# A change to a kernel

A Trainium2 kernel in Tile for eight cores. Each change is traced through the code before it is run; then its result is given, and at the end why.

## The inputs

From the reference program:

~~~python
kernel_name = 'mk_adaln_d1_jaxref_r8_61d2ea'
~~~

The reference program's inputs, by name, type and shape, before any split over the cores:

~~~text
L0_attn_x: bfloat16 [4, 512, 128]
L0_attn_Wd_q_w: bfloat16 [128, 64]
L0_attn_Wd_q_b: bfloat16 [64]
L0_attn_Wu_q_w: bfloat16 [64, 128]
L0_attn_Wu_q_b: bfloat16 [128]
L0_attn_Wq_r_w: bfloat16 [64, 128]
L0_attn_Wq_r_b: bfloat16 [128]
L0_attn_Wk_r_w: bfloat16 [128, 128]
L0_attn_Wk_r_b: bfloat16 [128]
L0_attn_Wd_kv_w: bfloat16 [128, 64]
L0_attn_Wd_kv_b: bfloat16 [64]
L0_attn_Wu_k_w: bfloat16 [64, 128]
L0_attn_Wu_k_b: bfloat16 [128]
L0_attn_Wu_v_w: bfloat16 [64, 128]
L0_attn_Wu_v_b: bfloat16 [128]
L0_attn_Wo_w: bfloat16 [128, 128]
L0_attn_Wo_b: bfloat16 [128]
L0_ffn_Wg: bfloat16 [128, 8]
L0_ffn_W1: bfloat16 [8, 128, 512]
L0_ffn_b1: bfloat16 [8, 512]
L0_ffn_W2: bfloat16 [8, 512, 128]
L0_ffn_b2: bfloat16 [8, 128]
L0_c: bfloat16 [4, 128]
L0_wmod: bfloat16 [128, 768]
~~~

## The kernel

This version passes the check below. Parts that the changes do not touch are left out, as marked.

~~~python
from contextlib import ExitStack
import numpy as np
import concourse.bass as bass
from concourse import mybir
F32, BF, F16, I32 = mybir.dt.float32, mybir.dt.bfloat16, mybir.dt.float16, mybir.dt.int32
ALU = mybir.AluOpType
ACT = mybir.ActivationFunctionType
AX = mybir.AxisListType
GROUP = [list(range(8))]
D, S, NQ, H, HD, E, FF = 128, 512, 256, 16, 8, 8, 512
TOPK = 512
NT = 64
SLACK = 0.125
SAFE = 80.0
BIAS_MM = {1, 4, 7, 10, 13}
WARM1, WARM2 = 9, 0
def input_shard_spec():
    return {"L0_attn_x": (("core_a", "core_b"), None, None), "L0_c": (("core_a", "core_b"), None)}
def _consts():
    import ml_dtypes
    p = np.arange(128)
    hb = (p[:, None] // 8 == p[None, :] // 8).astype(float)
    oz = np.zeros((128, 4, 32))
    for r in range(4):
        oz[:, r, 8 * r : 8 * r + 8] = 1
# ... lines 26 to 33 stand in the diff
    rope = np.stack([cs - 1, cs - 1, -sn, sn])
    rope = rope.astype(np.float32)
    rope = np.ascontiguousarray(rope.reshape(4, 2, 128, 2).transpose(0, 1, 3, 2)).reshape(4, S)
    sel = np.zeros((4, 32))
    sel[0, 0] = sel[1, 1] = sel[2, 0] = sel[3, 1] = 1
    iota = np.repeat(np.arange(1, NT + 1)[:, None], 16, 1).reshape(1, -1)
    iota = np.broadcast_to(iota, (128, NT * 16)).astype(ml_dtypes.bfloat16)
    return c16, c32, rope, sel.astype(np.float16), iota
def kernel(tc, ins, outs):
    nc = tc.nc
    pe, act, dve, pool, sp = nc.tensor, nc.scalar, nc.vector, nc.gpsimd, nc.sync
    A = {k[len("L0_") :]: v for k, v in ins.items()}
    out = outs[0]
    c16_h, c32_h, rope_h, sel_h, iota_h = _consts()
    c16_d = nc.inline_tensor(c16_h, name="k_c16")
    c32_d = nc.inline_tensor(c32_h, name="k_c32")
    rope_d = nc.inline_tensor(rope_h, name="k_rope")
    sel_d = nc.inline_tensor(sel_h, name="k_sel")
    iota_d = nc.inline_tensor(iota_h, name="k_iota")
    row = lambda ap: ap[:].rearrange("(o n) -> o n", o=1)
    with ExitStack() as es:
        sb = es.enter_context(tc.sbuf_pool(name="sb", bufs=1))
        def T(shape, dt, name):
# ... lines 57 to 85 stand in the diff
        sp.dma_start(out=wkr[:], in_=A["attn_Wk_r_w"][:, :])
        wq2 = T([64, 2, 128], BF, "wq2")
# ... lines 88 to 99 stand in the diff
        sp.dma_start(out=sel[:], in_=sel_d[:, :])
        wo = T([128, 128], BF, "wo")
        sp.dma_start(out=wo[:], in_=A["attn_Wo_w"][:, :])
        bo = T([1, 128], BF, "bo")
        sp.dma_start(out=bo[:], in_=row(A["attn_Wo_b"]))
        w1 = T([128, E, FF], BF, "w1")
        w2 = T([128, E, 4, 128], BF, "w2")
        for i in range(2):
            e = slice(4 * i, 4 * i + 4)
# ... lines 109 to 115 stand in the diff
        wg = T([128, E], BF, "wg")
        sp.dma_start(out=wg[:], in_=A["ffn_Wg"][:, :])
        b2 = T([E, 128], BF, "b2")
        sp.dma_start(out=b2[:], in_=A["ffn_b2"][:, :])
        iota = T([128, NT, 16], BF, "iota")
        sp.dma_start(out=iota[:].rearrange("p a b -> p (a b)"), in_=iota_d[:, :])
        pid_pe = nc.tensor.partition_id()
        off_pe = nc.tensor.snap((pid_pe % 2) * NQ)
        pid_pool = nc.gpsimd.partition_id()
        off_pool = nc.gpsimd.snap((pid_pool % 2) * NQ)
        nhalf_pool = nc.gpsimd.snap((pid_pool % 2) * 2)
        xof = T([128, 2, 128], F32, "xof")
        ones16 = T([128, 128], F16, "ones16")
        dve.memset(ones16[:], 1.0)
        eps = T([128, 1], F32, "eps")
        dve.memset(eps[:], 1e-5)
        onesb = T([128, 256], BF, "onesb")
        dve.memset(onesb[:], 1.0)
        brw = T([128, 3, 128], BF, "brw")
        dve.memset(brw[:, 0, :], 1.0078125 / TOPK / NT)
# ... lines 136 to 143 stand in the diff
        QM0 = T([32, NQ], F16, "QM0")
        modc = T([128, 4], F32, "modc")
        gab = T([128, 2, 128], F16, "gab")
        wog = T([128, 128], F16, "wog")
        bog = T([1, 128], F16, "bog")
# ... lines 149 to 164 stand in the diff
        ropeq = T([4, NQ], F32, "ropeq")
        scc = T([128, 128], F16, "scc")
        hT = T([128, S], F16, "hT")
# ... lines 168 to 177 stand in the diff
        first = set()
        def scores(g):
            us, sc = groups[g], SC(g)
            for t in range(2):
                for i, (h, half) in enumerate(us):
                    j, r = h // 4, h % 4
                    kt = 2 * half + t
# ... lines 185 to 217 stand in the diff
            agg(0)
            dve.bn_stats(st[:, 2, :], xt[:, 2, :])
            agg(1)
            dve.bn_stats(st[:, 3, :], xt[:, 3, :])
            agg(2)
            dve.tensor_copy(ccf[:], ccol[:])
            agg(3)
            dve.tensor_scalar(sce[:], sce[:], 1.0, None, ALU.add)
            lnv = T([128, 4], F32, "lnv")
            act.activation(lnv[:], mv[:, :, 1], ACT.Ln, bias=eps[:], scale=1.0)
# ... lines 228 to 361 stand in the diff
                dve.tensor_copy(gr[:], aux[:, 0:256])
                pool.tensor_scalar(gs[:], gr[:], 0.0, 2.0, ALU.is_ge, ALU.mult)
                pool.tensor_scalar(gs[:], gs[:], -1.0, None, ALU.add)
# ... lines 365 to 370 stand in the diff
                pool.tensor_tensor(wog[:], wo[:], gab[:, 0, :], ALU.mult)
                pool.tensor_tensor(bog[:], bof[:], gab[0:1, 0, :], ALU.mult)
            def fold_b1():
                pe.matmul(aux[:, 0:32], lhsT=b1r[:], rhs=ident[0:32, 0:32], start=True, stop=True, **MM)
                dve.tensor_copy(b1c[:], aux[:, 0:32])
            def fold_w2(e):
# ... lines 377 to 401 stand in the diff
                    qall = s3.tile([128, NQ], F16, name="qall")
                    dve.tensor_tensor(qall[:], QM[:, 0, :], QM[:, 1, :], ALU.add)
                    dve.tensor_tensor(qall[:], qall[:], QM[:, 2, :], ALU.add)
                    dve.tensor_tensor(qall[:], qall[:], QM[:, 3, :], ALU.add)
                    vt = s3.tile([128, 4, 128], F16, name="vt")
                    for n in range(4):
                        vzn = vz[:, n].rearrange("p h m -> p (h m)")
                        vzv = bass.AP(vzn.tensor, vzn.offset, [list(vzn.ap[0]), [128, 4], [40, 4], [1, 8]])
                        dve.tensor_copy(vt[:, n, :].rearrange("p (j r d) -> p j r d", j=4, r=4), vzv)
                    hcol = s3.tile([128, 1], F32, name="hcol")
                    mx = s3.tile([128, 2], F32, name="mx")
                    mh = s3.tile([128, 2, 128], BF, name="mh")
# ... lines 414 to 419 stand in the diff
                        for qt in range(2):
                            pe.matmul(sps, lhsT=qh[:, 128 * qt : 128 * qt + 128], rhs=KT[:], start=True, stop=True, **MM)
                            dve.reduce_max(mx[:, qt : qt + 1], sps, axis=AX.X)
                            dve.tensor_scalar(mh[:, qt, :], ident[:], mx[:, qt : qt + 1], -1.0, ALU.mult, ALU.mult)
                        for kt in range(4):
                            for qt in range(2):
                                q = slice(128 * qt, 128 * qt + 128)
                                pe.matmul(sc3[:, q], lhsT=KT[:, 128 * kt : 128 * kt + 128], rhs=qh[:, q], start=True, stop=False, **MM)
                                pe.matmul(sc3[:, q], lhsT=ones16[:], rhs=mh[:, qt, :], start=False, stop=True, **MM)
                            act.activation(pt3[:], sc3, ACT.Exp, scale=1.0 / 12)
                            pe.matmul(num3, lhsT=vt[:, kt, :], rhs=pt3[:], start=kt == 0, stop=kt == 3, **MM)
# ... lines 431 to 455 stand in the diff
            warm(WARM1)
        with tc.psum_pool(name="p4", bufs=1) as p4:
            HP = lambda shape, dt=F32: p4.tile(shape, dt, name="hp", bufs=3)
            MS = lambda shape: p4.tile(shape, F32, name="ms", bufs=1)
            ypb = [p4.tile([128, 512], F32, name=f"yp{i}") for i in range(4)]
            yp = lambda e, n: ypb[(0, 0, 1, 1, 2, 2, 3, 0)[e]][:, 256 * ((0, 1, 0, 1, 0, 1, 0, 0)[e]) + 128 * n : 256 * ((0, 1, 0, 1, 0, 1, 0, 0)[e]) + 128 * n + 128]
            st2 = T([128, 2, 6], F32, "st2")
            mv2 = T([128, 2, 2], F32, "mv2")
            for n in range(2):
                dve.bn_stats(st2[:, n, :], x1[:, n, :])
            for n in range(2):
                dve.bn_aggr(mv2[:, n, :], st2[:, n, :])
            ln2 = T([128, 2], F32, "ln2")
            act.activation(ln2[:], mv2[:, :, 1], ACT.Ln, bias=eps[:], scale=1.0)
            rs2 = T([128, 2], F32, "rs2")
            act.activation(rs2[:], ln2[:], ACT.Exp, scale=-0.5)
            xn2 = T([128, 2, 128], F16, "xn2")
            h2 = T([128, NQ], F16, "h2")
            wm = MS([128, 256])
            warm(WARM2, wm)
            h2p = [HP([128, 128]) for _ in range(2)]
            lgp = HP([128, 2, E])
            for n in range(2):
                dve.tensor_scalar(xn2[:, n, :], x1[:, n, :], mv2[:, n, 0:1], rs2[:, n : n + 1], ALU.subtract, ALU.mult)
                pe.matmul(h2p[n][:], lhsT=xn2[:, n, :], rhs=ident[:], start=True, stop=True, **MM)
            warm(2, wm)
            for n in range(2):
                q = slice(128 * n, 128 * n + 128)
                dve.tensor_scalar(h2[:, q], h2p[n][:], modc[:, 3:4], modc[:, 2:3], ALU.mult, ALU.add)
                pe.matmul(lgp[:, n, :], lhsT=h2[:, q], rhs=wg[:], start=True, stop=True, **MM)
            lg = T([128, E, 2], F32, "lg")
            dve.tensor_copy(lg[:], lgp[:].rearrange("p n e -> p e n"))
            lx = T([128, 8, 2], F32, "lx")
            with tc.collective(replica_groups=GROUP, shared_outs=[lx[:]], sems=1) as cc:
                (recv,) = cc.sems
                cc.remote_dma_broadcast_einops(lx[:], lg[:], remote_sem=recv, rearrange="R p S n -> S p R n")
                cc.wait_inc(recv, 16, acquire=[lx[:]])
            gt = T([128, E, 2], F32, "gt")
            mk = T([128, 8, 2], F32, "mk")
            msk = T([128, 8, 2], F32, "msk")
            rr = [T([128, 16], F32, f"rr{i}") for i in range(3)]
            db = [T([128, 16], BF, f"db{i}") for i in range(3)]
            nn = [T([128, 1], F32, f"nn{i}") for i in range(3)]
            lxf = lx[:].rearrange("p r n -> p (r n)")
            def bracket():
                pn = T([128, 2], BF, "pn")
                scrap = T([128, 16], F32, "scrap")
                dve.tensor_scalar(scrap[:], lxf, 1e-20, 0.0, ALU.max, ALU.add, accum_out=pn[:, 0:1])
                dve.tensor_scalar(scrap[:], lxf, 0.0, 0.0, ALU.min, ALU.add, accum_out=pn[:, 1:2])
                br = MS([128, 2])
                pe.matmul(br[:, 0:1], lhsT=brw[:, 0, :], rhs=pn[:, 0:1], start=True, stop=False, **MM)
                pe.matmul(br[:, 0:1], lhsT=brw[:, 1, :], rhs=pn[:, 1:2], start=False, stop=True, **MM)
                pe.matmul(br[:, 1:2], lhsT=brw[:, 2, :], rhs=pn[:, 1:2], start=True, stop=True, **MM)
                rw = T([128, 1], F32, "rw")
                dve.reciprocal(rw[:], br[:, 0:1])
                dve.tensor_scalar(rr[0][:], lxf, br[:, 1:2], rw[:], ALU.subtract, ALU.mult)
                dve.tensor_scalar(db[0][:], rr[0][:], -1.0, float(NT), ALU.max, ALU.min)
            def search(it):
                ind = T([128, NT, 16], BF, "ind")
                dve.tensor_tensor(ind[:], db[it][:].unsqueeze(1).to_broadcast([128, NT, 16]), iota[:], ALU.is_ge)
                cnt = MS([128, NT])
                for v in range(16):
                    pe.matmul(cnt[:], lhsT=ones16[:], rhs=ind[:, :, v], start=(v == 0), stop=(v == 15), **MM)
                junk = T([128, NT], F32, "junk")
                off = -SLACK if it < 2 else 0.0
                dve.tensor_scalar(junk[:], cnt[:], float(TOPK) - 0.5, off, ALU.is_ge, ALU.add, accum_out=nn[it][:])
                if it < 2:
                    s = NT / (1.0 + SLACK)
                    dve.tensor_scalar(db[it + 1][:], rr[it][:], nn[it][:], s, ALU.subtract, ALU.mult)
                else:
                    dve.tensor_scalar(msk[:].rearrange("p r n -> p (r n)"), db[2][:], nn[2][:], None, ALU.is_ge)
            def refine(it):
                s = NT / (1.0 + SLACK)
                dve.tensor_scalar(rr[it + 1][:], rr[it][:], nn[it][:], s, ALU.subtract, ALU.mult)
            def gate_act():
                act.activation(gt[:], lg[:], ACT.Tanh, scale=0.5)
            def gate_dve():
                dve.tensor_scalar(gt[:], gt[:], 0.5, 0.5, ALU.mult, ALU.add)
            hids = {}
            def w1mm(k):
                e, c2 = k // 2, k % 2
                if c2 == 0:
                    hids[e] = hpool.tile([128, 4, NQ], BF, name="hid")
                hp = HP([128, 2, NQ])
                bm = k in BIAS_MM
                for t in range(2):
                    c = 2 * c2 + t
                    if bm:
                        pe.matmul(hp[:, t, :], lhsT=b1w[:, e, 128 * c : 128 * c + 128], rhs=onesb[:], start=True, stop=False, **MM)
# ... lines 545 to 547 left out
                else:
                    for t in range(2):
                        c = 2 * c2 + t
                        act.activation(hids[e][:, c, :], hp[:, t, :], ACT.Gelu, bias=b1c[:, 4 * e + c : 4 * e + c + 1])
# ... lines 552 to 556 left out
            ob = T([128, 2, 128], BF, "ob")
            wt = T([128, E, 2], F32, "wt")
            wt16 = T([128, 2, E], F16, "wt16")
            wtT = T([E, NQ], F16, "wtT")
            def exchange():
                with tc.collective(replica_groups=GROUP, shared_outs=[mk[:]], sems=1) as cc:
                    (recv,) = cc.sems
                    cc.remote_dma_broadcast_einops(mk[:], msk[:], remote_sem=recv, rearrange="R p S n -> S p R n")
                    cc.wait_inc(recv, 16, acquire=[mk[:]])
                dve.tensor_tensor(wt[:], mk[:], gt[:], ALU.mult)
                dve.tensor_copy(wt16[:], wt[:].rearrange("p e n -> p n e"))
            def combine(e):
                for n in range(2):
                    dve.scalar_tensor_tensor(ob[:, n, :] if e == E - 1 else acc[:, n, :], yp(e, n), wt[:, e, n : n + 1], x1[:, n, :] if e == 0 else acc[:, n, :], ALU.mult, ALU.add)
            def bias2():
                bp = MS([128, 512])
                for n in range(2):
                    pe.matmul(bp[0:E, 256 + 128 * n : 384 + 128 * n], lhsT=wt16[:, n, :], rhs=ident[:], start=True, stop=True, **MM)
                dve.tensor_copy(wtT[:], bp[0:E, 256:512])
                for n in range(2):
                    pe.matmul(bp[:, 128 * n : 128 * n + 128], lhsT=wtT[:, 128 * n : 128 * n + 128], rhs=b2g[:], start=True, stop=True, **MM)
                dve.tensor_tensor(acc[:].rearrange("p n d -> p (n d)"), acc[:].rearrange("p n d -> p (n d)"), bp[:, 0:256], ALU.add)
            hpool = es.enter_context(tc.sbuf_pool(name="hp", bufs=3))
# ... lines 580 to 594 left out
            og = T([128, 8, 256], BF, "og")
            with tc.collective(replica_groups=GROUP, shared_outs=[og[:]], sems=1) as cc:
                (recv,) = cc.sems
                cc.remote_dma_broadcast_einops(og[:], ob[:].rearrange("p n d -> p (n d)"), remote_sem=recv, repeat="R p f -> S p R f")
                cc.wait_inc(recv, 16, acquire=[og[:]])
            sp.dma_start(out=out[:, :, :].rearrange("b s d -> (b s) d").rearrange("(r p n) d -> p r (n d)", p=128, n=2), in_=og[:])
        region.close()
~~~

## The check

Each version is built for the chip and then run in the instruction-level simulator with its race detector on. The run must end, and the outputs must be finite and agree with the reference within bounds. A version can fail by a data race, a semaphore race, a deadlock, NaN or inf, wrong values, a read of memory that it has not written, or a refusal by the build. The simulator fills memory that was never written with NaN and refuses most reads of bytes that still belong to an earlier tile. Tile gives a tile its slot at its first write; tiles of one tag take their slots in the order in which the code first writes them, while other ready work may be reordered; a deadlock over slots is found when the kernel is built. The race detector takes semaphore waits and drains, with what follows from them, as order. Queue order serves between TensorE's matmuls and transposes, except in the row-tile case below; on another engine it does not order a compute instruction's write after an earlier compute instruction's read, whatever the distance. It also counts as data races, when nothing orders them, two engines on one PSUM bank and 32-partition quadrant, reads included; two matmuls from different row tiles of one tiling mode into one bank and quadrant; and two Pool instructions in which different Q7 cores both read or both write the same 16 partitions, the cores being counted from each operand's start partition. A wait on an engine's compute instruction covers its earlier compute instructions. Most reads of SBUF or PSUM bytes last written under another tensor's name are refused, padding included.

## Change 1, to the kernel above

~~~diff
--- before.py
+++ after.py
@@ -26,8 +26,7 @@
     c16 = np.concatenate([hb, oz.reshape(128, 128)], 1).astype(np.float16)
     rmask = ((p[:, None] // 8) % 4 == np.arange(4)[None]).astype(np.float32)
     hmask = (p[:, None] // 8 == np.arange(16)[None]).astype(np.float32)
-    h0 = (p[:, None] < 8).astype(np.float32)
-    c32 = np.concatenate([rmask, h0, hmask], 1).astype(np.float32)
+    c32 = np.concatenate([rmask, hmask], 1).astype(np.float32)
     pos = np.arange(S, dtype=np.float32)
     ang = pos * np.float32(1.0 / 64)
     cs, sn = np.cos(ang), np.sin(ang)
@@ -57,29 +56,29 @@
             return sb.tile(shape, dt, name=name)
         region = ExitStack()
         region.enter_context(tc.manual_schedule())
-        act.preload_act_table_set("natural_log_exp_and_others")
         col = lambda ap: ap[:].rearrange("(n o) -> n o", o=1)
         xt = T([128, 4, 128], BF, "xt")
         sp.dma_start(out=xt[:].rearrange("p (h n) d -> p h n d", h=2), in_=A["attn_x"][0].rearrange("(h p n) d -> p h n d", p=128, n=2))
+        wmod = T([128, 768], BF, "wmod")
+        act.dma_start(out=wmod[:], in_=A["wmod"][:, :])
+        act.preload_act_table_set("natural_log_exp_and_others")
         ident = T([128, 128], F16, "ident")
         pool.memset(ident[:], 0.0)
         pool.affine_select(out=ident[:], in_=ident[:], pattern=[[-1, 128]], compare_op=ALU.not_equal, fill=1.0, base=0, channel_multiplier=1)
         b1w = T([128, E, FF], BF, "b1w")
-        pool.memset(b1w[:], 0.0)
         ccol = T([128, 1], BF, "ccol")
         bdc = T([128, 1], BF, "bdc")
-        bcol = T([128, 5], BF, "bcol")
+        bcol = T([128, 4], BF, "bcol")
         with nc.allow_non_contiguous_dma(reason="single columns"):
             sp.dma_start(out=ccol[:], in_=A["c"][:, :].rearrange("o d -> d o"))
-            pool.dma_start(out=bdc[64:128, :], in_=col(A["attn_Wd_kv_b"]))
             pool.dma_start(out=bdc[0:64, :], in_=col(A["attn_Wd_q_b"]))
-            for i, k in enumerate(("Wk_r_b", "Wu_k_b", "Wq_r_b", "Wu_q_b", "Wu_v_b")):
+            for i, k in enumerate(("Wq_r_b", "Wu_q_b", "Wu_v_b", "Wk_r_b")):
                 pool.dma_start(out=bcol[:, i : i + 1], in_=col(A["attn_" + k]))
+                if i == 1:
+                    pool.dma_start(out=bdc[64:128, :], in_=col(A["attn_Wd_kv_b"]))
         wd = T([128, 128], BF, "wd")
         sp.dma_start(out=wd[:, 0:64], in_=A["attn_Wd_q_w"][:, :])
         sp.dma_start(out=wd[:, 64:128], in_=A["attn_Wd_kv_w"][:, :])
-        wmod = T([128, 768], BF, "wmod")
-        sp.dma_start(out=wmod[:], in_=A["wmod"][:, :])
         wkv = T([128, 2, 128], BF, "wkv")
         sp.dma_start(out=wkv[64:128, 0, :], in_=A["attn_Wu_k_w"][:, :])
         wkr = T([128, 128], BF, "wkr")
@@ -88,12 +87,12 @@
         sp.dma_start(out=wq2[:, 0, :], in_=A["attn_Wq_r_w"][:, :])
         sp.dma_start(out=wq2[:, 1, :], in_=A["attn_Wu_q_w"][:, :])
         sp.dma_start(out=wkv[64:128, 1, :], in_=A["attn_Wu_v_w"][:, :])
+        c32 = T([128, 20], F32, "c32")
+        sp.dma_start(out=c32[:], in_=c32_d[:, :])
+        rmask, hmask = c32[:, 0:4], c32[:, 4:20]
         c16 = T([128, 256], F16, "c16")
         sp.dma_start(out=c16[:], in_=c16_d[:, :])
         hb, oz = c16[:, 0:128], c16[:, 128:256]
-        c32 = T([128, 21], F32, "c32")
-        sp.dma_start(out=c32[:], in_=c32_d[:, :])
-        rmask, h0m, hmask = c32[:, 0:4], c32[:, 4:5], c32[:, 5:21]
         rope = T([4, S], F32, "rope")
         sp.dma_start(out=rope[:], in_=rope_d[:, :])
         sel = T([4, 32], F16, "sel")
@@ -109,7 +108,6 @@
             sp.dma_start(out=w2[:, e], in_=A["ffn_W2"][e].rearrange("e (c p) h -> p e c h", p=128))
         b1r = T([32, 128], BF, "b1r")
         sp.dma_start(out=b1r[:], in_=A["ffn_b1"][:, :].rearrange("e (c f) -> (e c) f", f=128))
-        sp.dma_start(out=b1w[0:1], in_=A["ffn_b1"][:, :].rearrange("e (o f) -> o e f", o=1))
         for i in range(2):
             e = slice(4 * i, 4 * i + 4)
             sp.dma_start(out=w1[:, e, :], in_=A["ffn_W1"][e].rearrange("e d f -> d e f"))
@@ -136,8 +134,6 @@
         dve.memset(brw[:, 1, :], -1.359375 / 2048 / NT)
         dve.memset(brw[:, 2, :], 1.359375 / 2048)
         vz = T([128, 4, H, 32], F16, "vz")
-        slow = T([128, NQ], F16, "slow")
-        dve.memset(slow[:], 0.0)
         KT = T([128, S], F16, "KT")
         QM = T([128, 4, NQ], F16, "QM")
         KT0 = T([32, S], F16, "KT0")
@@ -149,16 +145,12 @@
         b2g = T([E, 128], F16, "b2g")
         w2g = T([128, E, 4, 128], F16, "w2g")
         b1c = T([128, 32], F32, "b1c")
-        scl = T([128, 1], F32, "scl")
-        scl0 = T([128, 1], F32, "scl0")
-        okc = T([128, 1], F32, "okc")
         flag = T([1, 1], I32, "flag")
         attnT = T([128, NQ], F16, "attnT")
         MM = dict(skip_group_check=True)
-        bkq = T([128, 2], F32, "bkq")
+        bq = T([128, 1], F32, "bq")
         bvc = T([128, 1], F16, "bvc")
-        zbs = T([128, 2], F16, "zbs")
-        cnt0 = T([128, 1], F32, "cnt0")
+        zbs = T([128, 1], F16, "zbs")
         sa16 = T([128, 1], F16, "sa16")
         zk = T([128, 4], F16, "zk")
         z4 = T([128, 4], F16, "z4")
@@ -168,10 +160,15 @@
         wkc = T([128, 128], F16, "wkc")
         wqc = T([128, 132], F16, "wqc")
         wvc = T([128, 128], F16, "wvc")
+        sq = T([128, S + NQ], BF, "sq")
+        qf = T([128, NQ], F16, "qf")
         attn = ExitStack()
         pA = attn.enter_context(tc.psum_pool(name="pA", bufs=1))
+        nd = pA.tile([128, 512], F32, name="nd")
+        aux = pA.tile([128, 512], F32, name="aux")
+        num, den = nd[:, 0:NQ], nd[:, NQ : 2 * NQ]
         pools = {}
-        ppool = attn.enter_context(tc.sbuf_pool(name="pp", bufs=3))
+        ppool = attn.enter_context(tc.sbuf_pool(name="pp", bufs=5))
         SC = lambda g: (pools["p1"] if g % 2 else pA).tile([128, 1536], F32, name="sc")
         units = [(4 * j + r, half) for r in (1, 2, 3, 0) for half in range(2) for j in (1, 2, 3, 0)]
         groups = [units[i : i + 3] for i in range(0, len(units), 3)]
@@ -185,33 +182,41 @@
                     kk, qq = (KT[32 * j : 32 * j + 32], QM[32 * j : 32 * j + 32, r, :]) if h else (KT0, QM0[:])
                     pe.matmul(sc[:, 512 * i + 256 * t : 512 * i + 256 * t + 256], lhsT=kk[:, 128 * kt : 128 * kt + 128], rhs=qq, start=True, stop=True, tile_position=(32 * j, 0), **MM)
             return sc
+        pts, pss = {}, {}
         def exps(g, sc):
             w = 512 * len(groups[g])
             pt = ppool.tile([128, 1536], BF, name="pt")
-            act.activation(pt[:, 0:w], sc[:, 0:w], ACT.Exp, scale=scl[:] if g < 9 else scl0[:])
-            return pt
-        def values(us, pt, ps):
+            act.activation(pt[:, 0:w], sc[:, 0:w], ACT.Exp, scale=1.0 / 12)
+            pts[g] = pt
+        def sums(g):
+            n = len(groups[g])
+            ps = ppool.tile([128, 3, NQ], BF, name="ps")
+            pv = pts[g][:, 0 : 512 * n].rearrange("p (i t q) -> p i t q", i=n, t=2)
+            dve.tensor_tensor(ps[:, 0:n, :], pv[:, :, 0, :], pv[:, :, 1, :], ALU.add)
+            pss[g] = ps
+        def values(b):
             for k, which in ((0, 0), (1, 0), (0, 1)):
-                for i, (h, half) in enumerate(us):
+                for u in range(4 * b, 4 * b + 4):
+                    (h, half), (g, i) = units[u], divmod(u, 3)
                     j, r = h // 4, h % 4
                     kt = 2 * half + k
                     st_ = j not in first
                     first.add(j)
-                    lhsT, rhs, dst = (vz[:, kt, h, :], pt[:, 512 * i + 256 * k : 512 * i + 256 * k + 256], pools["nd"][:, 0:NQ]) if which == 0 else (oz[:, 32 * r : 32 * r + 32], ps[:, i, :], pools["nd"][:, NQ:])
-                    pe.matmul(dst[32 * j : 32 * j + 32, :], lhsT=lhsT, rhs=rhs, start=st_, stop=r == 0 and half == 1, tile_position=(0, 32 * j), **MM)
+                    lhsT, rhs, dst = (vz[:, kt, h, :], pts[g][:, 512 * i + 256 * k : 512 * i + 256 * k + 256], num) if which == 0 else (oz[:, 32 * r : 32 * r + 32], pss[g][:, i, :], den)
+                    pe.matmul(dst[32 * j : 32 * j + 32, :], lhsT=lhsT, rhs=rhs, start=st_, stop=b == 7, tile_position=(0, 32 * j), **MM)
         with tc.psum_pool(name="p0", bufs=1) as p0:
-            B = [p0.tile([128, 512], F32, name=f"B{i}") for i in range(5)]
-            wdp, wqp, vp = B[0][:, 0:128], B[0][:, 128:260], B[0]
-            wcp, modp, bkp, bvp, badp = B[1][:, 0:256], B[1][:, 256:260], B[1][:, 260:261], B[1][:, 261:262], B[1][:, 262:263]
-            bqp, zbp, nkp = B[2][:, 0:1], B[2][:, 4:6], B[2]
-            htp = [B[4][:, 0:256], B[3][:, 0:256]]
-            ktp, qtp, nqp = B[3], B[4][:, 0:256], B[4][:, 256:512]
+            B = [p0.tile([128, 512], F32, name=f"B{i}") for i in range(3)]
+            wdp, wvp, wkp, wqp = B[0][:, 0:128], B[0][:, 0:128], B[0][:, 128:256], B[0][:, 256:388]
+            modp, bqp, zbp, bvp = B[1][:, 0:4], B[1][:, 8:9], B[1][:, 9:10], B[1][:, 10:11]
+            htp = [nd[:, 0:256], B[2][:, 0:256]]
+            ktp, qtp, vp = [B[2][:, 0:256], nd[:, 0:256]], aux[:, 0:256], aux
             sce = T([128, 1], F32, "sce")
             act.activation(sce[:], ccol[:], ACT.Exp, scale=-1.0)
             st = T([128, 4, 6], F32, "st")
             mv = T([128, 4, 2], F32, "mv")
             scr = T([128, 1], F32, "scr")
             ccf = T([128, 1], F32, "ccf")
+            sc1 = T([128, 1], F16, "sc1")
             agg = lambda n: dve.bn_aggr(mv[:, n, :], st[:, n, :])
             dve.bn_stats(st[:, 0, :], xt[:, 0, :])
             dve.bn_stats(st[:, 1, :], xt[:, 1, :])
@@ -228,134 +233,117 @@
             rs = T([128, 4], F32, "rs")
             act.activation(rs[:], lnv[:], ACT.Exp, scale=-0.5)
             dve.reciprocal(scr[:], sce[:])
-            dve.tensor_scalar(scc[:], ones16[:], ccf[:], scr[:], ALU.mult, ALU.mult)
+            dve.tensor_scalar(sc1[:], ccf[:], scr[:], None, ALU.mult)
             xn = T([128, 4, 128], F16, "xn")
             def norm(n):
                 dve.tensor_scalar(xn[:, n, :], xt[:, n, :], mv[:, n, 0:1], rs[:, n : n + 1], ALU.subtract, ALU.mult)
                 pe.matmul(htp[n // 2][:, 128 * (n % 2) : 128 * (n % 2) + 128], lhsT=xn[:, n, :], rhs=ident[:], start=True, stop=True, **MM)
+            pe.matmul(wdp, lhsT=wd[:], rhs=ident[:], start=True, stop=True, **MM)
             for i, j in enumerate((0, 1, 3, 4)):
-                pe.matmul(modp[:, i : i + 1], lhsT=wmod[:, 128 * j : 128 * j + 128], rhs=scc[:, 0:1], start=True, stop=True, **MM)
-            pe.matmul(wdp, lhsT=wd[:], rhs=ident[:], start=True, stop=True, **MM)
+                pe.matmul(modp[:, i : i + 1], lhsT=wmod[:, 128 * j : 128 * j + 128], rhs=sc1[:], start=True, stop=i % 2 == 0, **MM)
+                if i % 2:
+                    pe.matmul(modp[:, i : i + 1], lhsT=ident[:], rhs=ones16[:, 0:1], start=False, stop=True, **MM)
             wdT = T([128, 128], F16, "wdT")
             act.activation(wdT[:], wdp, ACT.Copy)
             norm(2)
             norm(3)
             dve.tensor_copy(modc[:], modp)
-            pe.matmul(wcp[:, 0:128], lhsT=wdT[64:128, :], rhs=wkv[64:128, 0, :], start=True, stop=True, **MM)
+            pe.matmul(wkp, lhsT=wdT[64:128, :], rhs=wkv[64:128, 0, :], start=True, stop=False, **MM)
+            pe.matmul(wkp, lhsT=ident[:], rhs=wkr[:], start=False, stop=True, **MM)
             norm(0)
-            dve.tensor_scalar(modc[:, 1:4:2], modc[:, 1:4:2], 1.0, None, ALU.add)
+            for i in range(2):
+                pe.matmul(wqp[:, 0:128], lhsT=wdT[0:64, :], rhs=wq2[:, i, :], start=i == 0, stop=i == 1, **MM)
+            for o, c in ((128, slice(0, 2)), (130, slice(1, 2)), (131, slice(0, 1))):
+                pe.matmul(wqp[:, o : o + c.stop - c.start], lhsT=wdT[0:64, :], rhs=wq2[:, 0, c], start=True, stop=True, **MM)
             norm(1)
             act.activation(hT[:, 256:512], htp[1], ACT.Copy, scale=modc[:, 1:2])
-            dve.tensor_tensor(wkc[:], wcp[:, 0:128], wkr[:], ALU.add)
+            act.activation(wkc[:], wkp, ACT.Copy)
+            act.activation(wqc[:], wqp, ACT.Copy)
+            dve.tensor_copy(sa16[:], modc[:, 0:1])
             dve.tensor_scalar(hT[:, 0:256], htp[0], modc[:, 1:2], None, ALU.mult)
-            dve.tensor_copy(sa16[:], modc[:, 0:1])
-            for i, w in enumerate((wq2[:, 0, :], wq2[:, 1, :])):
-                pe.matmul(wqp[:, 0:128], lhsT=wdT[0:64, :], rhs=w, start=i == 0, stop=i == 1, **MM)
-            for o, c in ((128, slice(0, 2)), (130, slice(1, 2)), (131, slice(0, 1))):
-                pe.matmul(wqp[:, o : o + c.stop - c.start], lhsT=wdT[0:64, :], rhs=wq2[:, 0, c], start=True, stop=True, **MM)
-            act.activation(wqc[:], wqp, ACT.Copy)
+            pool.memset(vz[:], 0.0)
             pool.tensor_copy(xof[:], xt[:, bass.ds(nhalf_pool, 2), :])
             for z, w in ((zk, wkr), (z4, ident)):
                 pool.tensor_copy(z[:, 0:2], w[:, 0:2])
                 pool.tensor_copy(z[:, 2:3], w[:, 1:2])
                 pool.tensor_copy(z[:, 3:4], w[:, 0:1])
-            bcf = T([128, 5], F32, "bcf")
-            pool.tensor_copy(bcf[:], bcol[:])
-            pool.memset(vz[:], 0.0)
             pool.tensor_copy(ropeq[:], rope[:, bass.ds(off_pool, NQ)])
-            sq = T([128, S + NQ], BF, "sq")
-            qf = T([128, NQ], F16, "qf")
-            pe.matmul(bkp, lhsT=wkv[64:128, 0, :], rhs=bdc[64:128, :], start=True, stop=False, **MM)
-            pe.matmul(bkp, lhsT=wkc[:], rhs=sa16[:], start=False, stop=True, **MM)
-            pe.matmul(ktp[:], lhsT=wkc[:], rhs=hT[:], start=True, stop=True, **MM)
-            dve.scalar_tensor_tensor(bkq[:, 0:1], bkp, bcf[:, 0:1], bcf[:, 1:2], ALU.add, ALU.add)
-            pe.matmul(qtp, lhsT=wqc[:, 0:128], rhs=hT[:, bass.ds(off_pe, NQ)], start=True, stop=True, **MM)
-            pe.matmul(bqp, lhsT=wq2[:, 0, :], rhs=bdc[0:64, :], start=True, stop=False, **MM)
-            pe.matmul(bqp, lhsT=wq2[:, 1, :], rhs=bdc[0:64, :], start=False, stop=False, **MM)
-            pe.matmul(bqp, lhsT=wqc[:, 0:128], rhs=sa16[:], start=False, stop=True, **MM)
-            pe.matmul(zbp[:, 0:1], lhsT=wq2[:, 0, :], rhs=bdc[0:64, :], start=True, stop=True, **MM)
-            dve.scalar_tensor_tensor(bkq[:, 1:2], bqp, bcf[:, 2:3], bcf[:, 3:4], ALU.add, ALU.add)
-            act.activation(sq[:, 0:S], ktp[:], ACT.Square, bias=bkq[:, 0:1])
-            dve.tensor_scalar(qf[:], qtp, bkq[:, 1:2], None, ALU.add)
-            act.activation(sq[:, S:], qf[:], ACT.Square)
-            pe.matmul(wcp[:, 128:256], lhsT=wdT[64:128, :], rhs=wkv[64:128, 1, :], start=True, stop=True, **MM)
-            dve.tensor_tensor(zbs[:, 0:1], zbp[:, 0:1], bcf[:, 2:3], ALU.add)
-            dve.tensor_scalar(QM[:, 1, :], qf[:], rmask[:, 1:2], None, ALU.mult)
+            qown = hT[:, bass.ds(off_pe, NQ)]
+            pe.matmul(ktp[1], lhsT=wkc[:], rhs=hT[:, 256:512], start=True, stop=True, **MM)
+            pe.matmul(bqp, lhsT=wqc[:, 0:128], rhs=sa16[:], start=True, stop=False, **MM)
+            for i in range(2):
+                pe.matmul(bqp, lhsT=wq2[:, i, :], rhs=bdc[0:64, :], start=False, stop=False, **MM)
+            for i in range(2):
+                pe.matmul(bqp, lhsT=ident[:], rhs=bcol[:, i : i + 1], start=False, stop=i == 1, **MM)
+            pe.matmul(ktp[0], lhsT=wkc[:], rhs=hT[:, 0:256], start=True, stop=True, **MM)
+            pe.matmul(qtp, lhsT=wqc[:, 0:128], rhs=qown, start=True, stop=True, **MM)
+            dve.tensor_copy(bq[:], bqp)
+            act.activation(KT[:, 0:256], ktp[0], ACT.Copy)
+            act.activation(KT[:, 256:512], ktp[1], ACT.Copy)
+            dve.tensor_scalar(QM[:, 1, :], qtp, bq[:], rmask[:, 1:2], ALU.add, ALU.mult)
+            sc0 = scores(0)
+            exps(0, sc0)
+            dve.tensor_scalar(qf[:], qtp, bq[:], None, ALU.add)
             for r in (2, 3, 0):
                 pool.tensor_scalar(QM[:, r, :], qf[:], rmask[:, r : r + 1], None, ALU.mult)
-            dve.tensor_scalar(KT[:], ktp[:], bkq[:, 0:1], None, ALU.add)
-            pe.matmul(nkp[:], lhsT=hb, rhs=sq[:, 0:S], start=True, stop=True, **MM)
-            pe.matmul(nqp, lhsT=hb, rhs=sq[:, S:], start=True, stop=True, **MM)
-            sc0 = scores(0)
-            nm = T([128, 2], F32, "nm")
-            dve.reduce_max(nm[:, 0:1], nkp[:], axis=AX.X)
-            dve.reduce_max(nm[:, 1:2], nqp, axis=AX.X)
-            bad = T([128, 1], BF, "bad")
-            dve.tensor_scalar(bad[:], nm[:, 0:1], nm[:, 1:2], float((12 * SAFE) ** 2), ALU.mult, ALU.is_ge)
-            act.activation(wvc[:], wcp[:, 128:256], ACT.Copy)
-            pe.matmul(badp, lhsT=ones16[:], rhs=bad[:], start=True, stop=True, **MM)
-            dve.tensor_scalar(scl[:], badp, 0.5, 1.0 / 12, ALU.is_lt, ALU.mult)
-            dve.tensor_copy(cnt0[:], badp)
+            pe.matmul(wvp, lhsT=wdT[64:128, :], rhs=wkv[64:128, 1, :], start=True, stop=True, **MM)
+            pe.matmul(zbp, lhsT=wq2[:, 0, :], rhs=bdc[0:64, :], start=True, stop=False, **MM)
+            pe.matmul(zbp, lhsT=ident[:], rhs=bcol[:, 0:1], start=False, stop=True, **MM)
+            dve.tensor_copy(wvc[:], wvp)
+            pe.matmul(bvp, lhsT=wkv[64:128, 1, :], rhs=bdc[64:128, :], start=True, stop=False, **MM)
+            pe.matmul(bvp, lhsT=ident[:], rhs=bcol[:, 2:3], start=False, stop=False, **MM)
+            pe.matmul(bvp, lhsT=wvc[:], rhs=sa16[:], start=False, stop=True, **MM)
+            dve.tensor_copy(zbs[:], zbp)
+            dve.tensor_copy(bvc[:], bvp)
             for n in range(4):
                 pe.matmul(vp[:, 128 * n : 128 * n + 128], lhsT=hT[:, 128 * n : 128 * n + 128], rhs=wvc[:], start=True, stop=True, **MM)
-            pt0 = exps(0, sc0)
-            pe.matmul(bvp, lhsT=wkv[64:128, 1, :], rhs=bdc[64:128, :], start=True, stop=False, **MM)
-            pe.matmul(bvp, lhsT=wvc[:], rhs=sa16[:], start=False, stop=True, **MM)
             for n in range(4):
                 vzn = vz[:, n].rearrange("p h m -> p (h m)")
                 vzv = bass.AP(vzn.tensor, vzn.offset, [list(vzn.ap[0]), [128, 4], [40, 4], [1, 8]])
                 dve.tensor_copy(vzv, vp[:, 128 * n : 128 * n + 128].rearrange("p (j r d) -> p j r d", j=4, r=4))
-            dve.tensor_tensor(bvc[:], bvp, bcf[:, 4:5], ALU.add)
-            dve.tensor_copy(zbs[:, 1:2], bcf[:, 0:1])
+            dve.tensor_scalar(scc[:], ones16[:], ccf[:], scr[:], ALU.mult, ALU.mult)
         with attn, tc.psum_pool(name="p1", bufs=1) as p1:
             pools["p1"] = p1
-            nd = p1.tile([128, 512], F32, name="nd")
-            aux = p1.tile([128, 512], F32, name="aux")
-            num, den = nd[:, 0:NQ], nd[:, NQ : 2 * NQ]
-            pools["nd"] = nd
             zt = T([4, S + NQ], F16, "zt")
             zb = T([4, 2], F32, "zb")
-            sq0 = T([32, S + NQ], BF, "sq0")
-            nm0 = T([32, 2], F32, "nm0")
-            bad0 = T([32, 1], BF, "bad0")
+            nm = T([128, 2], F32, "nm")
+            bad = T([128, 1], BF, "bad")
             bof = T([1, 128], F32, "bof")
             gm = T([128, 256], F32, "gm")
             gs = T([128, 256], F32, "gs")
             gr = T([128, 256], F32, "gr")
-            qown = hT[:, bass.ds(off_pe, NQ)]
             def rope_zk():
-                for i, w in enumerate((wqc[:, 128:132], zk[:])):
-                    pe.matmul(aux[0:4, 510 + i : 511 + i], lhsT=z4[:], rhs=zbs[:, i : i + 1], start=True, stop=False, **MM)
-                    pe.matmul(aux[0:4, 510 + i : 511 + i], lhsT=w, rhs=sa16[:], start=False, stop=True, **MM)
-                dve.tensor_copy(zb[:], aux[0:4, 510:512])
+                for i, (w, z) in enumerate(((wqc[:, 128:132], zbs[:]), (zk[:], bcol[:, 3:4]))):
+                    pe.matmul(nd[0:4, i : i + 1], lhsT=z4[:], rhs=z, start=True, stop=False, **MM)
+                    pe.matmul(nd[0:4, i : i + 1], lhsT=w, rhs=sa16[:], start=False, stop=True, **MM)
                 pe.matmul(aux[0:4, :], lhsT=zk[:], rhs=hT[:], start=True, stop=True, **MM)
+                dve.tensor_copy(zb[:], nd[0:4, 0:2])
                 dve.scalar_tensor_tensor(zt[:, 0:S], aux[0:4, :], zb[:, 1:2], rope[:], ALU.add, ALU.mult)
             def rope_zq():
                 pe.matmul(aux[0:4, 0:NQ], lhsT=wqc[:, 128:132], rhs=qown, start=True, stop=True, **MM)
                 dve.scalar_tensor_tensor(zt[:, S:], aux[0:4, 0:NQ], zb[:, 0:1], ropeq[:], ALU.add, ALU.mult)
             def rope_k():
-                pe.matmul(aux[0:32, :], lhsT=wkc[:, 0:32], rhs=hT[:], start=True, stop=False, **MM)
-                pe.matmul(aux[0:32, :], lhsT=sel[:], rhs=zt[:, 0:S], start=False, stop=True, **MM)
-                dve.tensor_scalar(KT0[:], aux[0:32, :], bkq[0:32, 0:1], None, ALU.add)
-                pool.tensor_tensor(sq0[:, 0:S], KT0[:], KT0[:], ALU.mult)
+                pe.matmul(aux[0:32, :], lhsT=sel[:], rhs=zt[:, 0:S], start=True, stop=True, **MM)
+                dve.tensor_tensor(KT0[:], aux[0:32, :], KT[0:32, :], ALU.add)
             def rope_q():
-                pe.matmul(aux[0:32, 0:NQ], lhsT=wqc[:, 0:32], rhs=qown, start=True, stop=False, **MM)
-                pe.matmul(aux[0:32, 0:NQ], lhsT=sel[:], rhs=zt[:, S:], start=False, stop=True, **MM)
-                dve.tensor_scalar(QM0[:], aux[0:32, 0:NQ], bkq[0:32, 1:2], h0m[0:32], ALU.add, ALU.mult)
-                pool.tensor_tensor(sq0[:, S:], QM0[:], QM0[:], ALU.mult)
-            def rope_nk():
-                pe.matmul(aux[0:32, :], lhsT=hb[0:32, 0:32], rhs=sq0[:, 0:S], start=True, stop=True, **MM)
-                dve.reduce_max(nm0[:, 0:1], aux[0:32, :], axis=AX.X)
-            def rope_nq():
-                pe.matmul(aux[0:32, 0:NQ], lhsT=hb[0:32, 0:32], rhs=sq0[:, S:], start=True, stop=True, **MM)
-                dve.reduce_max(nm0[:, 1:2], aux[0:32, 0:NQ], axis=AX.X)
-                dve.tensor_scalar(bad0[:], nm0[:, 0:1], nm0[:, 1:2], float((12 * SAFE) ** 2), ALU.mult, ALU.is_ge)
-            def guard0():
-                pe.matmul(aux[:, 0:1], lhsT=ones16[0:32, :], rhs=bad0[:], start=True, stop=True, **MM)
-                dve.tensor_tensor(cnt0[:], cnt0[:], aux[:, 0:1], ALU.add)
-                dve.tensor_scalar(okc[:], cnt0[:], 0.5, None, ALU.is_lt)
-                dve.tensor_scalar(scl0[:], okc[:], 1.0 / 12, None, ALU.mult)
-                dve.tensor_copy(flag[:], cnt0[0:1, :])
+                pe.matmul(aux[0:32, 0:NQ], lhsT=sel[:], rhs=zt[:, S:], start=True, stop=True, **MM)
+                dve.tensor_tensor(QM0[:], aux[0:32, 0:NQ], QM[0:32, 0, :], ALU.add)
+            def squares():
+                pool.tensor_tensor(sq[:, 0:S], KT[:], KT[:], ALU.mult)
+                pool.tensor_tensor(sq[:, S:], qf[:], qf[:], ALU.mult)
+            def squares0():
+                pool.tensor_tensor(sq[0:8, 0:S], KT0[0:8, :], KT0[0:8, :], ALU.mult)
+                pool.tensor_tensor(sq[0:8, S:], QM0[0:8, :], QM0[0:8, :], ALU.mult)
+            def norm_k():
+                pe.matmul(aux[:], lhsT=hb, rhs=sq[:, 0:S], start=True, stop=True, **MM)
+                dve.reduce_max(nm[:, 0:1], aux[:], axis=AX.X)
+            def norm_q():
+                pe.matmul(aux[:, 0:NQ], lhsT=hb, rhs=sq[:, S:], start=True, stop=True, **MM)
+                dve.reduce_max(nm[:, 1:2], aux[:, 0:NQ], axis=AX.X)
+                dve.tensor_scalar(bad[:], nm[:, 0:1], nm[:, 1:2], float((12 * SAFE) ** 2), ALU.mult, ALU.is_ge)
+            def guard():
+                pe.matmul(aux[:, 0:1], lhsT=ones16[:], rhs=bad[:], start=True, stop=True, **MM)
+                dve.tensor_copy(flag[:], aux[0:1, 0:1])
             def gates():
                 for i, j in enumerate((2, 5)):
                     pe.matmul(aux[:, 128 * i : 128 * i + 128], lhsT=scc[:], rhs=wmod[:, 128 * j : 128 * j + 128], start=True, stop=True, **MM)
@@ -365,6 +353,9 @@
                 pool.tensor_tensor(gm[:], gs[:], gr[:], ALU.mult)
                 pool.tensor_scalar(gm[:], gm[:], 0.25, None, ALU.max)
                 pool.tensor_tensor(gab[:].rearrange("p a b -> p (a b)"), gs[:], gm[:], ALU.mult)
+            def zero_b1():
+                pool.memset(b1w[:], 0.0)
+                sp.dma_start(out=b1w[0:1], in_=A["ffn_b1"][:, :].rearrange("e (o f) -> o e f", o=1))
             def fold_o():
                 pe.matmul(aux[0:1, 0:128], lhsT=bvc[:], rhs=wo[:], start=True, stop=True, **MM)
                 dve.tensor_tensor(bof[:], aux[0:1, 0:128], bo[:], ALU.add)
@@ -377,25 +368,41 @@
                 pool.tensor_tensor(w2g[:, e], w2[:, e], gab[:, 1:2, :].to_broadcast([128, 4, 128]), ALU.mult)
             def fold_b2():
                 pool.tensor_tensor(b2g[:], b2[:], gab[0:E, 1, :], ALU.mult)
-            extra = [[rope_zk], [gates, rope_zq], [rope_k], [rope_q], [rope_nk], [rope_nq], [guard0], [fold_b1], [fold_o], [fold_b2], []]
-            for e in range(E):
-                extra[e + 2].append(lambda e=e: fold_w2(e))
+            w2f = [lambda e=e: fold_w2(e) for e in range(E)]
+            extra = [[], [rope_zk, squares], [gates, zero_b1], [rope_zq], [rope_k, w2f[0]], [rope_q, squares0, w2f[1]], [norm_k, w2f[2]], [norm_q], [guard, fold_b1, w2f[3]], [fold_o, fold_b2, w2f[4]], [w2f[5], w2f[6], w2f[7]]]
+            after = {2: 0, 3: 1, 4: 2, 6: 3, 7: 4, 8: 5, 10: 6}
             scs = [sc0, scores(1)]
             for g, us in enumerate(groups):
-                pt = pt0 if g == 0 else exps(g, scs[g])
+                if g:
+                    exps(g, scs[g])
+                if g in after:
+                    values(after[g])
+                for f in extra[g]:
+                    f()
                 if g + 2 < len(groups):
                     scs.append(scores(g + 2))
-                n = len(us)
-                ps = ppool.tile([128, 3, NQ], BF, name="ps")
-                pv = pt[:, 0 : 512 * n].rearrange("p (i t q) -> p i t q", i=n, t=2)
-                dve.tensor_tensor(ps[:, 0:n, :], pv[:, :, 0, :], pv[:, :, 1, :], ALU.add)
-                values(us, pt, ps)
-                for f in extra[g]:
-                    f()
+                sums(g)
+            values(7)
+            dum = SC(0)
+            def warm(n, dst=dum):
+                for _ in range(n):
+                    pe.matmul(dst[:, 0:256], lhsT=ident[:], rhs=hT[:, 0:256], start=True, stop=True, **MM)
+            x1p = aux[:, 0:NQ]
+            for n in range(2):
+                pe.matmul(x1p[:, 128 * n : 128 * n + 128], lhsT=onesb[0:1, 0:128], rhs=bog[:], start=n == 0, stop=False, **MM)
+            warm(4)
+            dens = T([128, NQ], F32, "dens")
+            for n in range(2):
+                q = slice(128 * n, 128 * n + 128)
+                act.activation(dens[:, q], den[:, q], ACT.Ln)
+            for n in range(2):
+                q = slice(128 * n, 128 * n + 128)
+                act.activation(dens[:, q], dens[:, q], ACT.Exp, scale=-1.0)
+                dve.tensor_tensor(attnT[:, q], num[:, q], dens[:, q], ALU.mult)
             fl = nc.values_load(flag[0:1, 0:1], min_val=0, max_val=256)
             with tc.If(fl > 0):
                 with tc.sbuf_pool(name="sp3", bufs=1) as s3:
-                    ps = SC(0)
+                    ps = SC(1)
                     sps, sc3, num3, den3 = ps[:, 0:512], ps[:, 512:768], ps[:, 1024:1280], ps[:, 1280:1536]
                     dve.tensor_copy(KT[0:8, :], KT0[0:8, :])
                     dve.tensor_copy(QM[0:32, 0, :], QM0[:])
@@ -414,6 +421,7 @@
                     qh = s3.tile([128, NQ], F16, name="qh")
                     pt3 = s3.tile([128, NQ], BF, name="pt3")
                     rd3 = s3.tile([128, NQ], F32, name="rd3")
+                    dve.memset(attnT[:], 0.0)
                     with tc.For_i(0, H, 1) as h:
                         dve.tensor_copy(hcol[:], hmask[:, bass.ds(h, 1)])
                         dve.tensor_scalar(qh[:], qall[:], hcol[:], None, ALU.mult)
@@ -431,25 +439,9 @@
                             pe.matmul(den3, lhsT=ones16[:], rhs=pt3[:], start=False, stop=kt == 3, **MM)
                         dve.reciprocal(rd3[:], den3)
                         dve.scalar_tensor_tensor(rd3[:], num3, hcol[:], rd3[:], ALU.mult, ALU.mult)
-                        dve.tensor_tensor(slow[:], slow[:], rd3[:], ALU.add)
-            dum = SC(0)
-            def warm(n, dst=dum):
-                for _ in range(n):
-                    pe.matmul(dst[:, 0:256], lhsT=ident[:], rhs=hT[:, 0:256], start=True, stop=True, **MM)
-            x1p = aux[:, 0:NQ]
-            for n in range(2):
-                pe.matmul(x1p[:, 128 * n : 128 * n + 128], lhsT=onesb[0:1, 0:128], rhs=bog[:], start=n == 0, stop=False, **MM)
-            for n in range(2):
-                pe.matmul(x1p[:, 128 * n : 128 * n + 128], lhsT=slow[:, 128 * n : 128 * n + 128], rhs=wog[:], start=False, stop=False, **MM)
-            warm(4)
-            dens = T([128, NQ], F32, "dens")
+                        dve.tensor_tensor(attnT[:], attnT[:], rd3[:], ALU.add)
             for n in range(2):
                 q = slice(128 * n, 128 * n + 128)
-                act.activation(dens[:, q], den[:, q], ACT.Ln)
-            for n in range(2):
-                q = slice(128 * n, 128 * n + 128)
-                act.activation(dens[:, q], dens[:, q], ACT.Exp, scale=-1.0)
-                dve.scalar_tensor_tensor(attnT[:, q], num[:, q], okc[:], dens[:, q], ALU.mult, ALU.mult)
                 pe.matmul(x1p[:, q], lhsT=attnT[:, q], rhs=wog[:], start=False, stop=True, **MM)
             x1 = T([128, 2, 128], F32, "x1")
             dve.tensor_tensor(x1[:].rearrange("p n d -> p (n d)"), x1p, xof[:].rearrange("p n d -> p (n d)"), ALU.add)
~~~

### Trace

1. The hunks in order.
   - `c32` shrinks to 20 columns.
   - `wmod` moves to an `act` DMA. `bcol` has 4 columns, order `Wq_r_b, Wu_q_b, Wu_v_b, Wk_r_b`.
   - The `b1w` memset and its row DMA move into `zero_b1`.
   - `slow`, `scl`, `scl0`, `okc`, `cnt0`, `bcf`, `sq0` go; `sq`, `qf`, `bq` are declared early.
   - `nd` and `aux` move from `p1` to `pA`; `pp` goes from 3 to 5 buffers; `p0` keeps three banks.
   - `exps` scales by 1/12; `values(b)` works on blocks of four units; `sums` is split off.
   - The projection prologue is rearranged: biases are added by `ident` matmuls, and the K bias is dropped except in the rope term.
   - The rope and guard functions and the `extra` schedule are rewritten.
   - The slow path now overwrites `attnT`, uses `SC(1)`, and follows the normalisation.

2. PSUM space. `pA` holds `sc` (1536 fp32, 3 banks), `nd` and `aux`: 5. `p0` adds 3, making 8. Later `p1` adds its `sc`: 8 again. `dum = SC(0)` and `ps = SC(1)` use different pools, so `dum` can stay live across the If. SBUF grows by two slots each of `pt` (3072 B) and `ps` (1536 B), 9216 B, less what is removed; growth is small.

3. Constants and columns. `np.concatenate([rmask, hmask], 1)` is 4+16 = 20, matching `c32[:, 4:20]`. `bqp` takes bcol 0 and 1, `bvp` 2, `zbp` 0, the K rope 3: all match the new order. `bdc[64:128]` is loaded at i == 1 and read by `bvp`.

4. `modc`. For i = 1, a `start=True` matmul is followed at once by `lhsT=ident, rhs=ones16[:, 0:1], start=False`. The start cleared the bank's bits and set column 1, so the second adds 1. Column 2's start clears bits, not data. Columns 1 and 3 get the +1 that the removed `dve.tensor_scalar` gave.

5. Reuse of `nd`, `aux` and `B`. `htp[0]` and `ktp[1]` share `nd`; the write of `ktp[1]` comes in the code after `dve.tensor_scalar(hT[:, 0:256], htp[0], ...)`. `htp[1]` and `ktp[0]` share B[2], and `act.activation(hT[:, 256:512], htp[1], ...)` is earlier. `qtp` is read for `QM[:, 1, :]` and `qf` before `vp` overwrites `aux`. These are cross-engine dependences on tiles, for which waits are generated. `wqp` columns 0:132 are all written (128, then 2, 1, 1) before `wqc` copies them.

6. Do matmuls of different row tiles meet in one bank? `wkp` uses `wdT[64:128, :]` (row tile 64) and `wqp` uses `wdT[0:64, :]` (row tile 0); both lie in B[0], all quadrants. The old code had them in B[1] and B[0]. The Trainium skill's PSUM page says that TensorE writes from different row tiles of one tiling mode into one bank and quadrant raise a collision. Three pairs are traced here.
   - `wqp` then `wvp` (row 64): `wvp` comes after `act.activation(wqc[:], wqp, ACT.Copy)`, and readers of this bank are waited for; that wait follows `wqp`. Ordered.
   - `wkp` then `wqp`: no reader stands between. Between them stand `pe.matmul(wkp, lhsT=ident[:], rhs=wkr[:], ...)`, a K=128 matmul in the same bank, and `norm(0)`, also K=128.
   - `zbp` (row 0) then `bvp` (row 64) in B[1]: `pe.matmul(zbp, lhsT=ident[:], ...)`, K=128, lies between.

7. The last two pairs rest on queue order through a full-height matmul. The 64-row matmul and the 128-row one are of different tiling modes, so the exception for row tiles of one mode does not apply to either neighbour: half-tile before full, full before the other half-tile. The TensorE page of the Trainium skill states that MATMULs start and complete in program order. Chained, this gives an order, though none by semaphore. That is the thinnest place in the diff.

8. Accumulation elsewhere. `bqp` runs four matmuls in a row after one start; `zbp` and `bvp` are also unbroken within their bank. `zbp` is read for `zbs` after the `bvp` matmuls in the code, and the waits generated for that dependence keep PE and VectorE from meeting on B[1].

9. `values` by hand. Units 4b..4b+3 need groups u // 3.
   - b=0 at g=2 needs 0 and 1; sums(1) ran at the end of g=1.
   - b=3 at g=6 needs 4 and 5; b=5 at g=8 needs 6 and 7; b=6 at g=10 needs 8 and 9.
   - b=7 follows sums(10) and needs 9 and 10.

   Slots: `pt` of g=5 reuses g=0's, last read at g=2; g=10 reuses g=5's, last read by values(4) at g=7. All releases precede the need, so no slot cycle appears.

10. Bits in `nd`. `rope_zk` at g=1 sets bits in columns 0:2, and `zb` is copied before values(0). Block 0 has j = 1, 2, 3, 0; each first matmul starts its own quadrant, clearing both halves. The first `den` writes therefore overwrite and later ones add.

11. Mathematics. Dropping the K bias and shift adds a constant per query over the keys, which softmax cancels. Head 0's rope term varies by key and does keep its bias: `zb[:, 1:2]` sums `z4` with bcol 3 and `zk` with `sa16`. `QM0` was masked by `h0m`; now `QM[0:32, 0, :]` is already masked to rows 0–7 by `rmask`, and `sel` writes only rows 0 and 1. `KT0` is KT plus the rope difference. The mask is thus replaced.

12. First readers. `KT0` (g=4) and `QM0` (g=5) serve head 0, r=0, j=0: units 27 and 31, groups 9 and 10. scores(9) is issued at g=7, later than both. `gates` at g=2 precedes `w2f[0]` at g=4; `fold_o` at g=9 precedes the use of `bog`. `squares` at g=1 and `squares0` at g=5 precede `norm_k` at g=6. Both Pool writes of `sq` start at partition 0, so the same cores own the same partitions.

13. Operands. New VectorE adds read one PSUM tensor and one SBUF tensor. `QM[:, 1, :]` uses two fp32 pointer scalars. Pool touches only SBUF. `ident` (fp16) against bf16 repeats the pairing of `wd` with `ident`.

14. Tail. `x1p` keeps its open group in `aux`; the slow path writes only SC(1) banks. `attnT` is written before the If, reset inside it, and read after. `den` is read by ScalarE before VectorE reads `num`, through the dependence on `dens`. Lines 545–547, 552–556 and 580–594 are left out; nothing printed shows them using a removed name.

15. Forecast: no certain fault was found. The riskiest new accesses are the opposite row tiles `wkp`/`wqp` in B[0] and `zbp`/`bvp` in B[1]; the `ident` matmuls between them close it by queue order across modes. If that order is not granted, a data race would come first. A pass is the likelier end.

Verdict before the run: it passes the check (chance of passing: 66 in 100).

### Result

The version failed with a data race.

~~~text
concourse.bass_interp.WorkerRaceCondition: Worker process crashed during simulation: 1 (exit code 1), 2 (exit code 1), 3 (exit code 1), 4 (exit code 1), 5 (exit code 1), 6 (exit code 1), 7 (exit code 1), 8 (exit code 1)
Worker 1 raised bass_rust.PsumBankConflict: PSUM bank conflict (core 0): PE WRITE(B0_211) and the earlier PE WRITE(B0_211) both use PSUM bank 5, partitions 0-31, and nothing orders them: the earlier instruction is PE instruction #20 and engine PE is only synchronized with PE instructions through #14. PSUM collision: two Tensor Engine matmuls from different row tiles (stationary operands at SBUF partitions 64 and 0, tiling mode 64x128) write the same PSUM bank quadrant (partitions 0-127 and 0-127) without ordering. The PE array runs different row tiles of one tiling mode concurrently; on trn2 t [cut]
Prior Instruction I-252 :  PE Matmult wait:S[DMAHW5_88]>=16 out=[dt.float32@B0_211_set+128:[[512, 128], [1, 128]]] in=[dt.bfloat16@wkv_123_set+16384:[[256, 64], [1, 128]], dt.float16@wdT_245_set+8192:[[128, 64], [1, 128]]] start_tensor_calc=True stop_tensor_calc=False tile_size=(64, 128) tile_position=(64, 0) ldweights=False  layer=timed_kernel
Current Instruction I-256 :  PE Matmult wait:S[DMAHW7_88]>=16 out=[dt.float32@B0_211_set+256:[[512, 128], [1, 128]]] in=[dt.bfloat16@wq2_127_set:[[256, 64], [1, 128]], dt.float16@wdT_245_set:[[128, 64], [1, 128]]] start_tensor_calc=True stop_tensor_calc=False tile_size=(64, 128) tile_position=(0, 0) ldweights=False  layer=timed_kernel
Prior Instruction Traceback:
File "kernel.py", line 251, in kernel
pe.matmul(wkp, lhsT=wdT[64:128, :], rhs=wkv[64:128, 0, :], start=True, stop=False, **MM)
~~~

## Trying a fix

Steps 6 and 7 name the pair: prior I-252 (`wkp`, row 64) and current I-256 (`wqp`, row 0), B0, bank 5; PE is synchronized through #14 only, short of #20. `wkp` needs another bank, and free `aux` serves; `zbp`/`bvp` need a read between them.

~~~diff
--- before.py
+++ after.py
@@ -207,5 +207,5 @@
         with tc.psum_pool(name="p0", bufs=1) as p0:
             B = [p0.tile([128, 512], F32, name=f"B{i}") for i in range(3)]
-            wdp, wvp, wkp, wqp = B[0][:, 0:128], B[0][:, 0:128], B[0][:, 128:256], B[0][:, 256:388]
+            wdp, wvp, wkp, wqp = B[0][:, 0:128], B[0][:, 0:128], aux[:, 0:128], B[0][:, 256:388]
             modp, bqp, zbp, bvp = B[1][:, 0:4], B[1][:, 8:9], B[1][:, 9:10], B[1][:, 10:11]
             htp = [nd[:, 0:256], B[2][:, 0:256]]
@@ -291,8 +291,8 @@
             pe.matmul(zbp, lhsT=ident[:], rhs=bcol[:, 0:1], start=False, stop=True, **MM)
             dve.tensor_copy(wvc[:], wvp)
+            dve.tensor_copy(zbs[:], zbp)
             pe.matmul(bvp, lhsT=wkv[64:128, 1, :], rhs=bdc[64:128, :], start=True, stop=False, **MM)
             pe.matmul(bvp, lhsT=ident[:], rhs=bcol[:, 2:3], start=False, stop=False, **MM)
             pe.matmul(bvp, lhsT=wvc[:], rhs=sa16[:], start=False, stop=True, **MM)
-            dve.tensor_copy(zbs[:], zbp)
             dve.tensor_copy(bvc[:], bvp)
             for n in range(4):
~~~

`wkp` is copied to `wkc` before `qtp` overwrites `aux`, and the two row tiles never share a bank. The first `bvp` matmul must now wait for VectorE's read of `zbp` in B[1], which itself waits for the `zbp` matmuls. No bank is added and the values are unchanged. The remaining risk is a later fault that the early stop hid, in the rope, guard or `values` schedule; no such fault shows in the printed code. Chance of passing: 77 in 100.

The patched version passed the check.

The run confirms that with `wkp` in `aux` no conflict is reported and the outputs agree; the patched version was not run on a chip. The move cures the reported fault. The earlier `zbs` copy was not tested alone. Of "the two row tiles never share a bank": this holds for `wkp` and `wqp`, but `wvp` and `wqp` still share `B[0]`, ordered by the `wqc` copy.

## Why change 1 failed

The deciding rule is in the check's text: queue order serves between TensorE's matmuls and transposes, except between two matmuls from different row tiles of one tiling mode into one bank and quadrant. A full-height `ident` matmul between two such tiles is not counted as order. The PSUM page leaves this synchronization to software. Before the change `wcp` lay in `B[1]` and `wqp` in `B[0]`, so separate banks protected them.

Chip harm is unclear: that page measures a collision for different row tiles of one mode, but the TensorE page says that MATMULs start and complete in program order, and no printed measurement has full-height matmuls between the pair.

The trace in hindsight. Step 7 went wrong. Step 6 had found the pair and the lines between; step 7 then said that the exception "does not apply to either neighbour" and chained the neighbours into an order. The check excepts different row tiles of one tiling mode in one bank and quadrant from queue order, and nothing in it says that a matmul of another mode restores that order. With both in `B[0]`, what was needed was a wait that covers the `wkp` matmul, or an explicit drain, and the first reader of `wkp`, `act.activation(wkc[:], wkp, ACT.Copy)`, comes after both.

Step 15 named this as the first failure if queue order were refused, yet forecast a pass. Step 6 rightly closed `wqp` before `wvp` by the `wqc` copy. Its third pair, `zbp` and `bvp` in `B[1]`, has the same form. No run shows whether it too would be reported; in the patched version the `zbs` copy stands between them.

To carry over. When a change repacks PSUM outputs, list each bank's matmuls by tiling mode and by the partition where their operands of fewer than 128 rows start. Two different row tiles of one mode that write one quadrant there need separate banks, or a wait or an explicit drain between them, such as a wait that follows a reader of the first output; a full-height matmul between them is not counted as one.
